# A change to a kernel

A Trainium2 kernel in raw Bass. Each change is traced through the code before it is run; then its result is given, and at the end why.

## The inputs

From the reference program:

~~~python
kernel_name = 'mk_vit_tower_cls_d2_tok_img512_r4_858d69'
~~~

The reference program's inputs, by name, type and shape:

~~~text
x: float32 [4, 3, 224, 224]
cls_tok: float32 [1, 1, 128]
L0_tok_W: float32 [128, 48]
L0_tok_b: float32 [128]
L0_tok_cls: float32 [1, 1, 128]
L0_attn_ln_g: float32 [128]
L0_attn_ln_b: float32 [128]
L0_attn_W_in: float32 [512, 128]
L0_attn_conv_w: float32 [256, 1, 4]
L0_attn_conv_b: float32 [256]
L0_attn_W_B: float32 [16, 256]
L0_attn_W_C: float32 [16, 256]
L0_attn_W_dt: float32 [256, 256]
L0_attn_b_dt: float32 [256]
L0_attn_log_A: float32 [256, 16]
L0_attn_W_out: float32 [128, 256]
L0_ffn_Wr: float32 [128, 8]
L0_ffn_W1: float32 [8, 128, 512]
L0_ffn_b1: float32 [8, 512]
L0_ffn_W2: float32 [8, 512, 128]
L0_ffn_b2: float32 [8, 128]
L1_attn_w_qkv: float32 [384, 128]
L1_attn_w_proj: float32 [128, 128]
L1_attn_b_proj: float32 [128]
L1_ffn_ln_scale: float32 [128]
L1_ffn_ln_bias: float32 [128]
L1_ffn_shared_in_w: float32 [512, 128]
L1_ffn_shared_out_w: float32 [128, 256]
L1_ffn_shared_out_b: float32 [128]
L1_ffn_expert_in_w: float32 [512, 128]
L1_ffn_expert_out_weight: float32 [8, 128, 256]
L1_ffn_expert_out_bias: float32 [8, 128]
L1_ffn_group_gate_w: float32 [2, 128]
L1_ffn_expert_gate_w: float32 [8, 128]
L1_ffn_group_bias: float32 [2]
L1_ffn_expert_bias: float32 [8]
~~~

## The kernel

This version passes the check below. Parts that the changes do not touch are left out, as marked.

~~~python
from contextlib import ExitStack
import numpy as np
import concourse.bass as bass
from concourse import mybir
from concourse.alu_op_type import AluOpType as ALU
F32 = mybir.dt.float32
BF16 = mybir.dt.bfloat16
I32 = mybir.dt.int32
U32 = mybir.dt.uint32
ACT = mybir.ActivationFunctionType
AX = mybir.AxisListType
ds = bass.ds
P = 128
# ... lines 14 to 16 left out
NS = 16
KC = 4
PV = 48
NPATCH = 3136
T = NPATCH + 2
NTOK = BATCH * T
W = 448
W0 = W + 2
# ... lines 25 to 36 left out
SPAN = 785
NLG = 16 * SPAN
def need(eng, sem, value):
    if isinstance(value, int) and value <= 0:
        return
    eng.wait_ge(sem, value)
# ... lines 43 to 61 left out
        for use, bank, kind in WORK_ORDER:
# ... lines 63 to 67 left out
def build(nc, a, out, upto="C", debug=None):
    debug = debug or {}
    with ExitStack() as ctx:
        def sb(name, shape, dt=F32):
            return ctx.enter_context(nc.sbuf_tensor(name, shape, dt))
        def ps(name, shape, dt=F32):
            return ctx.enter_context(nc.psum_tensor(name, shape, dt))
        def sem(name):
# ... lines 76 to 125 left out
def phase_a(nc, ctx, mem, a, h_rows, n_rows, logits, progs):
    def sb(name, shape, dt=F32):
        return mem.enter_context(nc.sbuf_tensor("a_" + name, shape, dt))
    def ps(name, shape, dt=F32):
        return mem.enter_context(nc.psum_tensor("a_" + name, shape, dt))
    def sem(name):
# ... lines 132 to 141 left out
    btok, cls2, gain, bias = cols[:, 0:1], cols[:, 1:3], cols[:, 3:4], cols[:, 4:5]
# ... lines 143 to 149 left out
    eps_cols = sb("eps_cols", [P, 2])
# ... lines 151 to 189 left out
    s_weights, s_const, s_neg_a = sem("weights"), sem("const"), sem("neg_a")
    s_patches = [sem(f"patches{s}") for s in range(2)]
    s_full = [sem(f"full{i}") for i in range(2)]
    s_free = [sem(f"free{i}") for i in range(2)]
    s_sq, s_l1, s_r1, s_r12, s_n1, s_hn, s_xn = map(sem, ("sq", "l1", "r1", "r12", "n1", "hn", "xn"))
    s_tail, s_bch, s_cf, s_bcm, s_bc, s_c_rows = map(sem, ("tail", "bch", "cf", "bcm", "bc", "c_rows"))
    s_abs, s_spe, s_spl, s_spu, s_spd, s_spm, s_dt, s_dtx = map(
        sem, ("abs", "spe", "spl", "spu", "spd", "spm", "dt", "dtx"))
    s_b, s_da, s_dbx, s_scan, s_hc, s_sum = map(sem, ("b", "da", "dbx", "scan", "hc", "sum"))
    s_cs = [sem(f"cs{s}") for s in range(2)]
    s_yz, s_sq2, s_r2 = map(sem, ("yz", "sq2", "r2"))
    s_lg_out, s_th_out, s_tn_out, s_end = sem("lg_out"), sem("th_out"), sem("tn_out"), sem("end")
# ... lines 202 to 204 left out
    def tile_of(use, g):
        return work[nth[use, g.i][0]]
    def result(eng, use, g):
        bank, n = nth[use, g.i]
        eng.wait_ge(s_full[bank], n + 1)
        return s_free[bank]
    def taken(eng, use, g):
        bank, n = nth[use, g.i]
        eng.wait_ge(s_free[bank], n + 1)
    def sync(sp):
# ... lines 215 to 227 left out
        def store_rows(g, tile, rows, done):
            base = g.image * RB
            if g.first:
                sp.dma_start(rows[base + T:base + T + SHIFT, :], tile[0:SHIFT, 0:D]).then_inc(done, 16)
# ... lines 232 to 239 left out
        for rows in (h_rows, n_rows):
            for b in range(BATCH):
                sp.dma_start(rows[b * RB + T + SHIFT:(b + 1) * RB + SHIFT, :], zero_rows[:]).then_inc(s_end, 16)
            sp.dma_start(rows[0:SHIFT, :], zero_rows[0:SHIFT, :]).then_inc(s_end, 16)
        sp.dma_start(logits[:, NTOK:NLG], least[:]).then_inc(s_end, 16)
        for q, p, r in turns:
# ... lines 246 to 260 left out
            if r:
                taken(sp, "logit", r)
                sp.dma_start(logits[:, r.image * T + r.at:r.image * T + r.at + r.w], lg[:, 0:r.w]).then_inc(s_lg_out, 16)
                taken(sp, "trn", r)
                store_rows(r, tn, n_rows, s_tn_out)
    def tensor(pe):
# ... lines 267 to 272 left out
        def spread(g, n):
            if n == 0:
                pe.wait_ge(s_bc, g.i + 1)
            need(pe, s_dbx, g.i * NS + n)
            pe.matmul(b_bank[:, 0:g.w], sel[:, n, :], bc[g.slot][:, 0:g.w], start=True, stop=True).then_inc(s_b, 1)
# ... lines 278 to 366 left out
    def scalar(act):
# ... lines 368 to 370 left out
        act.activation(neg_a[:], log_a, ACT.Exp).then_inc(s_neg_a, 1)
        act.copy(xn[:, 0:KC - 1], zeros[:]).then_inc(s_tail, 1)
        def decay(g, n):
# ... lines 374 to 376 left out
            for d in range(2):
                k = g.i * 2 * NS + 2 * n + d
                need(act, s_scan, k + 1 - DA_RING)
                act.activation(da[:, k % DA_RING, 0:g.w], dt[g.slot][:, d, 0:g.w], ACT.Exp,
                               scale=neg_a[:, d * NS + n:d * NS + n + 1]).then_inc(s_da, 1)
        for q, p, r in turns:
            for n in range(NS):
# ... lines 384 to 387 left out
                if p:
# ... lines 389 to 396 left out
                    if n == 1:
                        result(act, "cen", p)
                        act.activation(sq[:, 0:w], tile_of("cen", p)[:, 0:w], ACT.Square).then_inc(s_sq, 1)
                    if n == 2:
                        free = result(act, "var", p)
                        v = tile_of("var", p)[:, 0:w]
                        if p.i:
                            taken(act, "cen", chunk(p.i - 1))
                        act.activation(l1[:, 0:w], v, ACT.Ln, bias=eps_cols[:, 0:1]).then_inc(s_l1, 1)
                        act.activation(l12[:, 0:w], v, ACT.Ln, bias=eps_cols[:, 1:2]).then_inc(free, 1)
                        act.wait_ge(s_l1, p.i + 1)
                        act.activation(l1[:, 0:w], l1[:, 0:w], ACT.Exp, scale=-0.5).then_inc(s_r1, 1)
                        taken(act, "var", p)
                        act.activation(l12[:, 0:w], l12[:, 0:w], ACT.Exp, scale=-0.5).then_inc(s_r12, 1)
# ... lines 411 to 415 left out
                    if n == 6:
# ... lines 417 to 419 left out
                        for d in range(2):
                            free = result(act, f"xm{d}", p)
                            act.activation(xm[:, d, 0:w], tile_of(f"xm{d}", p)[:, 0:w], ACT.Silu,
                                           bias=conv_b[:, d:d + 1]).then_inc(free, 1)
# ... lines 424 to 428 left out
                    if n == 7:
                        act.copy(xn[:, 0:KC - 1], zeros[:] if p.c == NCH - 1 else xn[:, w:w + KC - 1]).then_inc(s_tail, 1)
                        result(act, "bc", p)
                        need(act, s_c_rows, 16 * p.i)
                        act.copy(cf[32:32 + NS, 0:w], tile_of("bc", p)[32:32 + NS, 0:w]).then_inc(s_cf, 1)
                        act.copy(bc[p.slot][:, 0:w], tile_of("bc", p)[:, 0:w]).then_inc(s_bch, 1)
                    if n in (7, 8):
# ... lines 436 to 438 left out
                        act.activation(spx[:, d, 0:w], tile_of(f"dt{d}", p)[:, 0:w], ACT.Identity,
                                       bias=dt_b[:, d:d + 1]).then_inc(free, 1)
                    if n == 8:
                        taken(act, "bc", p)
                        act.copy(bc[p.slot][64:128, 0:w], bcr[64:128, 0:w]).then_inc(s_bcm, 1)
                    if n == 9:
# ... lines 445 to 448 left out
                        act.activation(spe[:, :, 0:w], spe[:, :, 0:w], ACT.Exp, scale=-1.0).then_inc(s_spe, 1)
                    if n == 10:
                        act.wait_ge(s_spe, p.i + 1)
                        act.activation(spl[:, :, 0:w], spe[:, :, 0:w], ACT.Ln, bias=1.0).then_inc(s_spl, 1)
                if r:
                    w = r.w
                    if n == 3:
                        free = result(act, "out", r)
                        act.copy(h1[:, 0:w], tile_of("out", r)[:, 0:w]).then_inc(free, 1)
                    if n == 8:
                        result(act, "cen2", r)
                        act.activation(sq2[:, 0:w], tile_of("cen2", r)[:, 0:w], ACT.Square).then_inc(s_sq2, 1)
                    if n == 10:
# ... lines 462 to 465 left out
                        act.activation(l2[:, 0:w], l2[:, 0:w], ACT.Exp, scale=-0.5).then_inc(s_r2, 1)
                    for use, at, dst, done, outs in (("trh", 11, th, s_th_out, r.outs_before),
                                                     ("logit", 13, lg, s_lg_out, r.i),
                                                     ("trn", 14, tn, s_tn_out, r.outs_before)):
                        if n == at:
# ... lines 471 to 474 left out
                            if m == TT and r.cut > TT:
                                act.copy(dst[0:r.cut, 0:D], src[0:r.cut, 0:D])
                                act.copy(dst[0:m, D:wide], src[0:m, D:wide]).then_inc(free, 1)
                            else:
                                act.copy(dst[0:m, 0:wide], src[0:m, 0:wide]).then_inc(free, 1)
    def vector(dve):
# ... lines 481 to 492 left out
        dve.tensor_scalar(neg_a[:], neg_a[:], -1.0, None, ALU.mult).then_inc(s_neg_a, 1)
        def inject(g, n):
# ... lines 495 to 498 left out
            dve.tensor_tensor(dbx[:, (g.i * NS + n) % DBX_RING, :, 0:g.w], dtx[g.slot][:, :, 0:g.w],
                              b_bank[:, 0:g.w].unsqueeze(1).to_broadcast([P, 2, g.w]), ALU.mult).then_inc(s_dbx, 1)
        def scan(g, n, d):
# ... lines 502 to 508 left out
            dve.tensor_tensor_scan(h[:, n, d, 0:g.w], da[:, (g.i * 2 * NS + k) % DA_RING, 0:g.w],
                                   dbx[:, (g.i * NS + n) % DBX_RING, d, 0:g.w], state, ALU.mult, ALU.add).then_inc(s_scan, 1)
        for q, p, r in turns:
            for n in range(NS):
# ... lines 513 to 522 left out
                if p:
                    w = p.w
                    if n == 3:
                        x = tile_of("cen", p)[:, 0:w]
                        dve.wait_ge(s_r1, p.i + 1)
                        need(dve, s_hn, p.i)
                        dve.tensor_tensor(n1[:, 0:w], x, l1[:, 0:w], ALU.mult).then_inc(s_n1, 1)
                        dve.wait_ge(s_r12, p.i + 1)
                        dve.scalar_tensor_tensor(out=u[:, 0:w], in0=x, scalar=(1 + EPS) ** -0.5, in1=l12[:, 0:w],
                                                 op0=ALU.mult, op1=ALU.mult
                                                 ).then_inc(s_free[nth["cen", p.i][0]], 1)
                    if n == 8:
                        dve.wait_ge(s_bch, p.i + 1)
                        dve.tensor_tensor(bcr[64:128, 0:w], tile_of("bc", p)[64:128, 0:w], bc[p.slot][64:128, 0:w],
                                          ALU.subtract).then_inc(s_free[nth["bc", p.i][0]], 1)
                    if n == 9:
                        dve.wait_ge(s_bcm, p.i + 1)
                        dve.tensor_tensor(bc[p.slot][96:128, 0:w], bcr[96:128, 0:w], bc[p.slot][96:128, 0:w],
                                          ALU.subtract).then_inc(s_bc, 1)
# ... lines 542 to 551 left out
                if p and n == 10:
                    dve.wait_ge(s_spu, p.i + 1)
                    dve.scalar_tensor_tensor(out=yt[:, :, 0:p.w], in0=yt[:, :, 0:p.w], scalar=-1.0,
                                             in1=spe[:, :, 0:p.w], op0=ALU.add, op1=ALU.subtract).then_inc(s_spd, 1)
                if r and n == 11:
                    dve.wait_ge(s_r2, r.i + 1)
                    dve.tensor_tensor(n2[:, 0:r.w], tile_of("cen2", r)[:, 0:r.w], l2[:, 0:r.w], ALU.mult
                                      ).then_inc(s_free[nth["cen2", r.i][0]], 1)
# ... lines 560 to 592 left out
    progs.update(after_a=after_a, a_sync=sync, a_scalar=scalar, a_vector=vector, a_gpsimd=gpsimd, a_tensor=tensor)
def phase_b(nc, ctx, mem, a, h_rows, n_rows, logits, after_a, progs):
    def sb(name, shape, dt=F32):
        return mem.enter_context(nc.sbuf_tensor("b_" + name, shape, dt))
    def ps(name, shape, dt=F32):
        return mem.enter_context(nc.psum_tensor("b_" + name, shape, dt))
    def sem(name):
# ... lines 600 to 611 left out
    rank = sb("rank", [P, SPAN])
# ... lines 613 to 622 left out
    before = sb("before", [P, P])
# ... lines 624 to 626 left out
    small = sb("small", [P, 16])
# ... lines 628 to 652 left out
    s_in, s_dve, s_pe, s_act = sem("in"), sem("dve"), sem("pe"), sem("act")
    s_w = [sem(f"w{s}") for s in range(2)]
    s_lists, s_index = sem("lists"), sem("index")
    s_mine, s_gather, s_tr, s_xt, s_logit, s_wexp, s_hid_mm, s_hid, s_out_mm, s_og, s_scatter = (
        sem("mine"), [sem(f"gather{s}") for s in range(2)], sem("tr"), sem("xt"), sem("logit"), sem("wexp"),
        sem("hid_mm"), sem("hid"), sem("out_mm"), sem("og"), sem("scatter"))
# ... lines 659 to 675 left out
    def vector(dve):
# ... lines 677 to 682 left out
        dve.memset(small[:, 11:12], 0.0).then_inc(s_out_mm, 2 * TILES)
        dve.memset(small[:, 12:13], 0.0).then_inc(s_hid, 2)
        dve.memset(small[:, 13:14], 0.0).then_inc(s_og, 2)
# ... lines 686 to 778 left out
        for e in range(E0):
# ... lines 780 to 786 left out
            for i in range(TILES):
                dve.wait_ge(s_out_mm, e * TILES + (2 * TILES + i + 1))
                dve.tensor_scalar(og[s][i][:], p_o[i % 2][:, 0:D], wexp[s][:, i:i + 1], mine[s][:, 2:3],
                                  ALU.mult, ALU.mult).then_inc(s_og, 1)
    def scalar(act):
        act.wait_ge(s_dve, progs["n_negmax"])
        act.activation(tmp_a[:], x[:], ACT.Exp, bias=small[:, 1:2], accum_out=small[:, 2:3]).then_inc(s_act, 1)
        act.preload_act_table_set("gelu_and_others")
        with act.Fori(0, E0 // 2) as j:
            for s in range(2):
                e = j * 2 + s
                act.wait_ge(s_w[s], j * 64 + 64)
                for half in range(2):
                    for f in range(FT):
                        g = half * FT + f
                        act.wait_ge(s_hid_mm, e * 2 * FT + (g + 1))
                        act.activation(hid[:, f, half * 512:half * 512 + 512], p_h[f % 2][:], ACT.Gelu,
                                       bias=b1[s][:, f:f + 1]).then_inc(s_hid, 1)
                act.wait_ge(s_mine, e * 2 + 2)
                act.wait_ge(s_logit, e + 1)
                act.activation(wexp[s][:], p_l[:, 0:TILES], ACT.Exp, bias=mine[s][:, 1:2]).then_inc(s_wexp, 1)
                act.preload_act_table_set("gelu_and_others")
    def tensor(pe):
        pe.wait_ge(s_dve, progs["n_rowmax"])
        pe.matmul(p_small[0:1, 0:P], small[:, 0:1], ident[:], start=True, stop=True).then_inc(s_pe, 1)
# ... lines 812 to 814 left out
        pe.matmul(p_small[:, 129:130], group[:], small[:, 3:4], start=True, stop=True).then_inc(s_pe, 1)
# ... lines 816 to 819 left out
        pe.matmul(p_small[:, 129:130], group[:], small[:, 3:4], start=True, stop=True).then_inc(s_pe, 1)
        pe.matmul(p_small[:, 130:131], before[:], small[:, 4:5], start=True, stop=True).then_inc(s_pe, 1)
        pe.wait_ge(s_dve, progs["n_sel"])
        pe.matmul(p_small[:, 131:132], before[:], small[:, 5:6], start=True, stop=True).then_inc(s_pe, 1)
        pe.wait_ge(s_act, 1)
        pe.matmul(p_small[:, 132:133], group[:], small[:, 2:3], start=True, stop=True).then_inc(s_pe, 1)
# ... lines 826 to 861 left out
    def gpsimd(pool):
# ... lines 863 to 868 left out
        def scatter(e, s):
            need(pool, s_scatter, e * 16 * TILES)
# ... lines 871 to 879 left out
    progs.update(b_sync=sync, b_scalar=scalar, b_vector=vector, b_gpsimd=gpsimd, b_tensor=tensor)
    return lambda eng: eng.wait_ge(s_scatter, 16 * TILES * E0)
GT = 4
GW = GT * P
NG = BATCH * RPI // GW
NH, DH = 8, 16
E1, EG = 8, 4
# ... lines 887 to 898 stand in the diff
        yield [b + k if 0 <= b + k < NG else None for k in range(5)]
def bank_table():
    nth, done = {}, {}
    for turn in group_turns():
        at = dict(zip(STAGES, turn))
        for use, bank, stage in BANK_ORDER:
# ... lines 905 to 909 left out
def phase_c(nc, ctx, mem, a, h_rows, out, after_b, progs):
    def sb(name, shape, dt=F32):
        return mem.enter_context(nc.sbuf_tensor("c_" + name, shape, dt))
    def ps(name, shape, dt=F32):
        return mem.enter_context(nc.psum_tensor("c_" + name, shape, dt))
    def sem(name):
# ... lines 916 to 924 left out
    gate_b = sb("gate_b", [P, NGATE])
    bias9 = sb("bias9", [E1 + 1, D])
    cols = sb("cols", [P, 3])
    eps_cols = sb("eps_cols", [P, 2])
    picks = sb("picks", [P, E1])
    sel_e = sb("sel_e", [P, E1, P], BF16)
# ... lines 931 to 939 stand in the diff
    prod = [sb(f"prod{j}", [P, NH * NH * DH]) for j in range(GT)]
    score = sb("score", [P, GT * NH, NH])
    top = sb("top", [P, GT * NH])
    expo = sb("expo", [P, GT * NH, NH])
    denom = sb("denom", [P, GT * NH])
    prob = sb("prob", [P, GT * NH, NH])
    o = sb("o", [P, GT, D])
    ot = sb("ot", [P, 8, GT * 16])
    dealt = [sb(f"dealt{s}", [P, NH, GT * 16]) for s in range(2)]
    sq, lv, u = (sb(n, [P, GW]) for n in ("sq", "lv", "u"))
    h3 = [sb(f"h3{s}", [P, GW]) for s in range(3)]
    fl = [sb(f"fl{s}", [P, GW]) for s in range(2)]
    act_half = [sb(f"act_half{i}", [P, GW]) for i in range(2)]
    hid = [sb(f"hid{s}", [P, 4, GW]) for s in range(2)]
# ... lines 954 to 964 stand in the diff
        n = 1
        for v in shape:
            n *= v
        first = taken_cols[0]
        taken_cols[0] += n
        v = route[:, first:first + n]
        if len(shape) == 2:
            v = v.rearrange("p (a b) -> p a b", a=shape[0])
        if len(shape) == 3:
            v = v.rearrange("p (a b c) -> p a b c", a=shape[0], b=shape[1])
        return v
    gate0, in1, in0 = small(GT, 1), small(GT, 1), small(GT, 1)
# ... lines 977 to 983 stand in the diff
    gts = sb("gts", [P, GT, EG, EG])
    assert taken_cols[0] <= 512
    s_in, s_const = sem("in"), sem("const")
    s_x = [sem(f"x{s}") for s in range(3)]
# ... lines 988 to 994 stand in the diff
    s_route, s_gexp, s_c_b, s_c_r, s_c_m, s_comb, s_ex = map(
        sem, ("route", "gexp", "c_b", "c_r", "c_m", "comb", "ex"))
    LOADS = 13
    R_DIF, R_END = 8, 24
    nth = bank_table()
    turns = list(group_turns())
    def result(eng, use, c):
        bank, n = nth[use, c]
        eng.wait_ge(s_full[bank], n + 1)
        return s_free[bank]
    def taken(eng, use, c):
        bank, n = nth[use, c]
        eng.wait_ge(s_free[bank], n + 1)
    def tile_of(use, c):
        return banks[nth[use, c][0]]
    def sync(sp):
# ... lines 1011 to 1016 left out
        for X, U, N, A, L in turns:
            if L is not None:
                if L >= 3:
                    result(sp, "proj", L - 3)
                sp.dma_start(x[L % 3][:], h_rows[L * GW + SHIFT:(L + 1) * GW + SHIFT, :].rearrange(
                    "(j p) d -> p j d", p=P)).then_inc(s_x[L % 3], 16)
            if N is not None:
                s, k = N % 2, N // 2 + 1
                taken(sp, "o", N)
                sp.dma_start(heads[s], ot[:]).then_inc(s_heads[s], 16)
                sp.wait_ge(s_heads[s], k * 16)
                for j in range(8):
                    sp.dma_start(dealt[s][j * DH:(j + 1) * DH, :, :],
                                 heads[s][:, j, :].rearrange("(h d) c -> d h c", d=DH)).then_inc(s_dealt[s], 16)
            if X is not None:
                taken(sp, "acc", X)
                sp.dma_start(out[:, X * GW:(X + 1) * GW], res[X % 2][:]).then_inc(s_res[X % 2], 16)
        for s in range(2):
            sp.wait_ge(s_res[s], 16 * ((NG + 1 - s) // 2))
    def tensor(pe):
        def begin(use, c):
            bank, n = nth[use, c]
            need(pe, s_free[bank], n)
            return banks[bank]
# ... lines 1041 to 1044 left out
        for X, U, N, A, L in turns:
            def up(m):
                if U is not None:
                    if m == 0:
                        pe.wait_ge(s_fl, U + 1)
                    p = begin(f"up{m}", U)
                    end(f"up{m}", U, pe.matmul(p[:], w_up[:, m * P:(m + 1) * P], fl[U % 2][:], start=True, stop=True))
            def turn_n3():
                if A is not None:
                    p = begin("n3", A)
                    pe.wait_ge(s_n3, A + 1)
                    for j in range(GT):
                        mm = pe.transpose(p[:, j * P:(j + 1) * P], n3[:, j, :], ident[:])
                    end("n3", A, mm)
            def gates():
                if U is not None:
                    p = begin("gates", U)
                    for j in range(GT):
                        mm = pe.matmul(p[:, j * 16:j * 16 + NGATE], fl[U % 2][:, j * P:(j + 1) * P], w_gate[:],
                                       start=True, stop=True)
                    end("gates", U, mm)
            def turn_choice():
                if X is not None:
                    p = begin("trans", X)
                    pe.wait_ge(s_comb, X + 1)
                    for j in range(GT):
                        mm = pe.transpose(p[0:NC, j * P:(j + 1) * P], cc[:, j, 0:NC], ident[:])
                    end("trans", X, mm)
            def qkv_mm(j):
                if A is not None:
                    p = begin(f"qkv{j}", A)
                    taken(pe, "n3", A)
                    end(f"qkv{j}", A, pe.matmul(p[:, 0:3 * D], nt[:, j * P:(j + 1) * P], w_qkv[:], start=True,
                                                stop=True))
# ... lines 1079 to 1085 left out
            def shared():
                if X is not None:
                    p = begin("acc", X)
                    for k in range(2):
                        pe.matmul(p[:], w_so[:, k, :], hid[X % 2][:, k, :], start=(k == 0), stop=False)
                    pe.wait_ge(s_c_b, 2 * X + 2)
                    pe.matmul(p[:], bias9[:], c_t[:], start=False, stop=False)
            def spread(e):
# ... lines 1094 to 1100 stand in the diff
                    k = X * E1 + e
                    taken(pe, f"cb{e}", X)
                    p = tile_of("acc", X)
                    for i in range(2):
                        mm = pe.matmul(p[:], w_ex[:, i, e * D:(e + 1) * D], sc[:, k % SC_RING, i, :], start=False,
                                       stop=(e == E1 - 1 and i == 1))
                    if e == E1 - 1:
                        end("acc", X, mm)
                    else:
                        mm.then_inc(s_ex, 1)
            def project():
                if N is not None:
                    p = begin("proj", N)
# ... lines 1114 to 1120 left out
                    end("proj", N, mm)
            def center():
                if N is not None:
                    p = begin("cen", N)
                    end("cen", N, pe.matmul(p[:], cen_w[:], h3[N % 3][:], start=True, stop=True))
            def variance():
                if N is not None:
# ... lines 1128 to 1152 stand in the diff
            spread(3)
            project()
            expert(2)
            spread(4)
            center()
# ... lines 1158 to 1165 stand in the diff
            expert(7)
    def scalar(act):
        act.wait_ge(s_in, 16 * LOADS)
        act.wait_ge(s_const, 1)
        act.preload_act_table_set("natural_log_exp_and_others")
        for X, U, N, A, L in turns:
            def silu(i):
                if U is not None:
                    free = result(act, f"up{2 * i}", U)
                    if i >= 2:
                        taken(act, f"up{2 * i - 3}", U)
                    act.activation(act_half[i % 2][:], tile_of(f"up{2 * i}", U)[:], ACT.Silu).then_inc(free, 1)
            def qkv_copy(j):
                if A is not None:
# ... lines 1180 to 1189 stand in the diff
                if X:
# ... lines 1191 to 1226 stand in the diff
                taken(act, "var", N)
                act.activation(lv[:], lv[:], ACT.Exp, scale=-0.5).then_inc(s_r12, 1)
# ... lines 1229 to 1240 stand in the diff
        dve.memset(eps_cols[:, 0:1], EPS)
        dve.memset(cc[:], 0.0)
        dve.memset(eps_cols[:, 1:2], EPS * EPS / (1 + EPS)).then_inc(s_const, 1)
        dve.wait_ge(s_const, 1)
        dve.memset(cc[:, :, E1:E1 + 1], 1.0)
        dve.wait_ge(s_in, 16 * LOADS)
        dve.tensor_scalar(cen_w[:], ident[:], -1.0 / D, None, ALU.add)
        dve.tensor_copy(sel_e[:], picks[:].unsqueeze(2).to_broadcast([P, E1, P])).then_inc(s_const, 1)
        wide = [P, GT, EG]
        square = [P, GT, EG, EG]
        three = [P, GT, 3, EG]
        heads2 = [P, GT * NH, NH]
        for X, U, N, A, L in turns:
            steps = [0]
            def do(i):
                steps[0] += 1
                i.then_inc(s_route, 1)
                dve.wait_ge(s_route, U * R_END + steps[0])
            def stats_of():
                if L is not None:
                    dve.wait_ge(s_x[L % 3], (L // 3 + 1) * 16)
                    for j in range(GT):
                        i = dve.bn_stats(stats[:, j, :], x[L % 3][:, j, :])
                    i.then_inc(s_stats, 1)
                    dve.wait_ge(s_stats, L + 1)
                    dve.memset(marker[:], 0.0)
# ... lines 1267 to 1282 stand in the diff
                    free = result(dve, f"up{2 * i + 1}", U)
                    dve.tensor_tensor(hid[U % 2][:, i, :], act_half[i % 2][:], tile_of(f"up{2 * i + 1}", U)[:], ALU.mult
                                      ).then_inc(free, 1)
# ... lines 1286 to 1297 stand in the diff
                    free = result(dve, f"cb{e}", X)
                    if k >= SC_RING:
                        old = k - SC_RING
                        if old % E1 == E1 - 1:
                            result(dve, "acc", old // E1)
                        else:
                            dve.wait_ge(s_ex, old // E1 * (E1 - 1) + old % E1 + 1)
                    dve.tensor_tensor(sc[:, k % SC_RING, :, :], hid[X % 2][:, 2:4, :],
                                      tile_of(f"cb{e}", X)[:].unsqueeze(1).to_broadcast([P, 2, GW]), ALU.mult
                                      ).then_inc(free, 1)
            def finish():
                if X is not None:
                    free = result(dve, "acc", X)
                    if X >= 2:
                        dve.wait_ge(s_res[X % 2], (X // 2) * 16)
                    dve.tensor_tensor(res[X % 2][:], tile_of("acc", X)[:], h3[X % 3][:], ALU.add).then_inc(free, 1)
            def sum_scores(j):
                if A is not None:
                    dve.wait_ge(s_qk, A * GT + (j + 1))
                    dve.tensor_reduce(score[:, j * NH:(j + 1) * NH, :],
                                      prod[j][:].rearrange("p (h g d) -> p h g d", h=NH, g=NH), AX.X, ALU.add
                                      ).then_inc(s_score, 1)
            def less_top():
                if A is not None:
                    dve.wait_ge(s_score, A * GT + GT)
                    dve.tensor_reduce(top[:], score[:], AX.X, ALU.max).then_inc(s_top, 1)
                    dve.wait_ge(s_top, A + 1)
                    dve.tensor_tensor(score[:], score[:], top[:].unsqueeze(2).to_broadcast(heads2), ALU.subtract
                                      ).then_inc(s_dif, 1)
            def probs():
                if A is not None:
                    dve.wait_ge(s_exp, A + 1)
                    dve.tensor_reduce(denom[:], expo[:], AX.X, ALU.add).then_inc(s_den, 1)
                    dve.wait_ge(s_den, A + 1)
                    dve.reciprocal(denom[:], denom[:]).then_inc(s_inv, 1)
                    dve.wait_ge(s_inv, A + 1)
                    dve.tensor_tensor(prob[:], expo[:], denom[:].unsqueeze(2).to_broadcast(heads2), ALU.mult
                                      ).then_inc(s_prob, 1)
            def sum_values(c, j):
                if c is not None:
                    dve.wait_ge(s_pv, c * GT + (j + 1))
                    if c:
                        result(dve, "o", c - 1)
                    dve.tensor_reduce(o[:, j, :], prod[j][:].rearrange("p (h g) -> p h g", g=NH), AX.X, ALU.add
                                      ).then_inc(s_o, 1)
            def rescale():
                if N is not None:
                    dve.wait_ge(s_r12, N + 1)
                    dve.scalar_tensor_tensor(out=u[:], in0=tile_of("cen", N)[:], scalar=(1 + EPS) ** -0.5, in1=lv[:],
                                             op0=ALU.mult, op1=ALU.mult).then_inc(s_free["M"], 1)
            def choose_group():
                free = result(dve, "gates", U)
                raw = tile_of("gates", U)[:, 0:GT * 16].rearrange("p (j k) -> p j k", k=16)
# ... lines 1351 to 1353 left out
                taken(dve, "gates", U)
                do(dve.tensor_tensor(in1, gate[:, :, 1:2], gate0, ALU.is_gt))
                do(dve.tensor_scalar(in0, in1, -1.0, 1.0, ALU.mult, ALU.add))
                do(dve.tensor_tensor(ea, gate[:, :, 2:2 + EG], in0.to_broadcast(wide), ALU.mult))
                do(dve.tensor_tensor(eb[:], gate[:, :, 2 + EG:2 + 2 * EG], in1.to_broadcast(wide), ALU.mult))
                do(dve.tensor_tensor(eown[:], ea, eb[:], ALU.add))
                do(dve.tensor_reduce(gmax, eown[:], AX.X, ALU.max))
                do(dve.tensor_tensor(esel, eown[:], gmax.unsqueeze(2).to_broadcast(wide), ALU.subtract))
            def choose_experts():
                dve.wait_ge(s_gexp, U + 1)
# ... lines 1364 to 1366 left out
                do(dve.tensor_tensor(ep[:], eexp[:], by_sum, ALU.mult))
                do(dve.tensor_tensor(ep_p, eexp[:], by_sum, ALU.mult))
# ... lines 1369 to 1372 left out
                do(dve.tensor_tensor(ge, ge, earlier[:], ALU.mult))
                do(dve.tensor_tensor(gts[:], gtt, later[:], ALU.mult))
                do(dve.tensor_tensor(ge, ge, gts[:], ALU.add))
                do(dve.tensor_reduce(rank, ge, AX.X, ALU.add))
                do(dve.tensor_scalar(sel[:], rank, 2.0, None, ALU.is_lt))
                do(dve.tensor_tensor(etop[:], ep_p, sel[:], ALU.mult))
# ... lines 1379 to 1381 left out
                do(dve.tensor_tensor(share[:], etop[:], tinv.unsqueeze(2).to_broadcast(wide), ALU.mult))
                if U:
                    result(dve, "trans", U - 1)
                for g, inside in enumerate((in0, in1)):
                    dve.tensor_tensor(cc[:, :, g * EG:(g + 1) * EG], sel[:], inside.to_broadcast(wide), ALU.mult)
                    copies = cc[:, :, 32:P].rearrange("p j (r k) -> p j r k", k=32)[:, :, :, g * EG:(g + 1) * EG]
# ... lines 1388 to 1425 stand in the diff
                taken(pool, f"qkv{j}", A)
                need(pool, s_o, A * GT + (j + 1 - GT))
                q, k = qkv[:, j, 0:D], qkv[:, j, D:2 * D]
                pool.tensor_tensor(prod[j][:].rearrange("p (h g d) -> p h g d", h=NH, g=NH),
                                   q.rearrange("p (h d) -> p h d", d=DH).unsqueeze(2).to_broadcast([P, NH, NH, DH]),
                                   k.rearrange("p (g d) -> p g d", d=DH).unsqueeze(1).to_broadcast([P, NH, NH, DH]),
                                   ALU.mult).then_inc(s_qk, 1)
            for j in range(GT) if A is not None else ():
                pool.wait_ge(s_prob, A + 1)
                v = qkv[:, j, 2 * D:3 * D]
                pool.tensor_tensor(prod[j][:].rearrange("p (h d g) -> p h d g", h=NH, g=NH),
                                   prob[:, j * NH:(j + 1) * NH, :].unsqueeze(2).to_broadcast([P, NH, DH, NH]),
                                   v.rearrange("p (g d) -> p d g", d=DH).unsqueeze(1).to_broadcast([P, NH, DH, NH]),
                                   ALU.mult).then_inc(s_pv, 1)
    progs.update(c_sync=sync, c_scalar=scalar, c_vector=vector, c_gpsimd=gpsimd, c_tensor=tensor)
def lay_out(i):
# ... lines 1442 to 1446 left out
    wbc = halves(np.concatenate([wb, z, wc, z, wb, z, wb, z], 0).T)
    cols = np.concatenate([
        f["L0_tok_b"][:, None], f["cls_tok"].reshape(D, 1), f["L0_tok_cls"].reshape(D, 1),
        f["L0_attn_ln_g"][:, None], f["L0_attn_ln_b"][:, None], f["L0_attn_conv_b"].reshape(2, P).T,
        f["L0_attn_b_dt"].reshape(2, P).T, halves(f["L0_attn_log_A"]).reshape(P, 2 * NS)], 1)
# ... lines 1452 to 1454 left out
    m = {"patches": x, "wtok": f["L0_tok_W"].T, "cols": cols, "w_in": f["L0_attn_W_in"].T,
         "ident": np.eye(P, dtype=np.float32), "picks": picks, "w_bc": wbc, "w_dt": halves(f["L0_attn_W_dt"].T),
         "taps": f["L0_attn_conv_w"].reshape(DI, KC).T,
         "w_out": halves(f["L0_attn_W_out"].T), "w_r": f["L0_ffn_Wr"]}
    part, col = np.arange(P)[:, None], np.arange(SPAN)[None, :]
    token = np.minimum(part % 16 * SPAN + col, NTOK - 1)
    image, t = token // T, token % T
    m["rows"] = (image * RB + np.where(t < SHIFT, t + T, t)).astype(np.int32)
# ... lines 1463 to 1473 left out
    m["w_qkv"] = f["L1_attn_w_qkv"].T
    m["w_proj"] = f["L1_attn_w_proj"].T
    pairs = lambda v: v.reshape(2, 2, P, D).transpose(1, 0, 2, 3).reshape(4 * P, D)
    m["w_up"] = np.concatenate([pairs(f["L1_ffn_shared_in_w"]), pairs(f["L1_ffn_expert_in_w"])], 0).T
    m["w_so"] = halves(f["L1_ffn_shared_out_w"].T)
    m["w_ex"] = halves(f["L1_ffn_expert_out_weight"].transpose(2, 0, 1).reshape(HF, E1 * D))
    m["w_gate"] = np.concatenate([f["L1_ffn_group_gate_w"], f["L1_ffn_expert_gate_w"]], 0).T
# ... lines 1481 to 1483 left out
    e = np.arange(EG)
    m["earlier"] = np.broadcast_to(e[None, :] < e[:, None], (P, GT, EG, EG)).astype(np.float32)
# ... lines 1486 to 1502 left out
~~~

## The check

Each version is built for the chip and then run in the instruction-level simulator with its race detector on. The run must end, and the outputs must be finite and agree with the reference within bounds. A version can fail by a data race, a semaphore race, a deadlock, NaN or inf, wrong values, a read of memory that it has not written, or a refusal by the build. The simulator fills memory that was never written with NaN and refuses most reads of bytes that still belong to an earlier tile.

## Change 1, to the kernel above

~~~diff
--- before.py
+++ after.py
@@ -887,12 +887,12 @@
 HF = 256
 NGATE = 2 + E1
 NC = 104
-BANK_ORDER = (("up0", "W0", "U"), ("up1", "W1", "U"), ("n3", "T", "A"), ("gates", "R", "U"), ("trans", "T", "X"),
-              ("up2", "W0", "U"), ("up3", "W1", "U"), ("qkv0", "Q", "A"), ("o", "T", "N"),
-              ("up4", "W0", "U"), ("up5", "W1", "U"), ("qkv1", "Q", "A"), ("acc", "ACC", "X"), ("cb0", "CB", "X"),
-              ("up6", "W0", "U"), ("up7", "W1", "U"), ("qkv2", "Q", "A"), ("cb1", "CB", "X"), ("qkv3", "Q", "A"),
-              ("cb2", "CB", "X"), ("cb3", "CB", "X"), ("proj", "M", "N"), ("cb4", "CB", "X"), ("cen", "M", "N"),
-              ("cb5", "CB", "X"), ("var", "T", "N"), ("cb6", "CB", "X"), ("cb7", "CB", "X"))
+BANK_ORDER = (("n3", "T", "A"), ("up0", "W0", "U"), ("up1", "W1", "U"), ("trans", "M", "X"), ("qkv0", "T", "A"),
+              ("gates", "R", "U"), ("up2", "W0", "U"), ("up3", "W1", "U"), ("qkv1", "T", "A"), ("o", "T", "N"),
+              ("acc", "ACC", "X"), ("qkv2", "T", "A"), ("up4", "W0", "U"), ("up5", "W1", "U"), ("qkv3", "T", "A"),
+              ("cb0", "CB0", "X"), ("cb1", "CB1", "X"), ("up6", "W0", "U"), ("up7", "W1", "U"), ("cb2", "CB0", "X"),
+              ("cb3", "CB1", "X"), ("proj", "M", "N"), ("cb4", "CB0", "X"), ("cen", "M", "N"), ("cb5", "CB1", "X"),
+              ("cb6", "CB0", "X"), ("var", "T", "N"), ("cb7", "CB1", "X"))
 STAGES = ("X", "U", "N", "A", "L")
 def group_turns():
     for b in range(-4, NG):
@@ -931,9 +931,9 @@
     earlier = sb("earlier", [P, GT, EG, EG])
     later = sb("later", [P, GT, EG, EG])
     x = [sb(f"x{s}", [P, GT, D]) for s in range(3)]
-    stats, mv = sb("stats", [P, GT, 6]), sb("mv", [P, GT, 2])
+    stats = sb("stats", [P, GT, 6])
     marker = sb("marker", [1, 1])
-    lnv, rstd = sb("lnv", [P, GT]), sb("rstd", [P, GT])
+    lnv, rstd, shift = (sb(n, [P, GT]) for n in ("lnv", "rstd", "shift"))
     n3 = sb("n3", [P, GT, D])
     nt = sb("nt", [P, GW])
     qkv = sb("qkv", [P, GT, 3 * D])
@@ -954,11 +954,10 @@
     cc = sb("cc", [P, GT, P])
     c_t = sb("c_t", [E1 + 1, GW])
     c_b = sb("c_b", [P, GW], BF16)
-    c_r = sb("c_r", [P, GW])
     sc = sb("sc", [P, SC_RING, 2, GW])
     res = [sb(f"res{s}", [P, GW]) for s in range(2)]
     heads = [nc.dram_tensor(f"heads{s}", [P, 8, GT * 16], F32, kind="Internal").ap() for s in range(2)]
-    banks = {n: ps("p_" + n, [P, 512]) for n in ("T", "Q", "R", "M", "W0", "W1", "ACC", "CB")}
+    banks = {n: ps("p_" + n, [P, 512]) for n in ("T", "R", "M", "W0", "W1", "ACC", "CB0", "CB1")}
     route = banks["R"]
     taken_cols = [64]
     def small(*shape):
@@ -977,7 +976,7 @@
     ea, esel, ep_p = (small(GT, EG) for _ in range(3))
     gmax, gsum, ginv, tsum, tinv = (small(GT) for _ in range(5))
     ge, gtt = small(GT, EG, EG), small(GT, EG, EG)
-    rank = small(GT, EG)
+    rank, mv = small(GT, EG), small(GT, 2)
     gate = sb("gate", [P, GT, NGATE])
     eb, eown, eexp, ep, sel, etop, share = (sb(n, [P, GT, EG]) for n in ("eb", "eown", "eexp", "ep", "sel", "etop",
                                                                           "share"))
@@ -988,7 +987,7 @@
     s_heads, s_dealt, s_res = ([sem(f"{n}{s}") for s in range(2)] for n in ("heads", "dealt", "res"))
     s_full = {n: sem("full_" + n) for n in banks}
     s_free = {n: sem("free_" + n) for n in banks}
-    s_stats, s_mv, s_lnv, s_rstd, s_n3 = map(sem, ("stats", "mv", "lnv", "rstd", "n3"))
+    s_stats, s_mv, s_lnv, s_rstd, s_shift, s_n3 = map(sem, ("stats", "mv", "lnv", "rstd", "shift", "n3"))
     s_qk, s_score, s_top, s_dif, s_exp, s_den, s_inv, s_prob, s_pv, s_o = map(
         sem, ("qk", "score", "top", "dif", "exp", "den", "inv", "prob", "pv", "o"))
     s_sq, s_lv, s_r12, s_fl = map(sem, ("sq", "lv", "r12", "fl"))
@@ -1094,7 +1093,7 @@
                 if X is not None:
                     p = begin(f"cb{e}", X)
                     if e == 0:
-                        pe.wait_ge(s_c_r, X + 1)
+                        taken(pe, "trans", X)
                     end(f"cb{e}", X, pe.matmul(p[:], sel_e[0:NC, e, :], c_b[0:NC, :], start=True, stop=True))
             def expert(e):
                 if X is not None:
@@ -1128,25 +1127,25 @@
                     p = begin("var", N)
                     pe.wait_ge(s_sq, N + 1)
                     end("var", N, pe.matmul(p[:], mean_w[:], sq[:], start=True, stop=True))
+            turn_n3()
             up(0)
             up(1)
-            turn_n3()
+            turn_choice()
+            qkv_mm(0)
             gates()
-            turn_choice()
             up(2)
             up(3)
-            qkv_mm(0)
+            qkv_mm(1)
             turn_o()
+            shared()
+            qkv_mm(2)
             up(4)
             up(5)
-            qkv_mm(1)
-            shared()
+            qkv_mm(3)
             spread(0)
+            spread(1)
             up(6)
             up(7)
-            qkv_mm(2)
-            spread(1)
-            qkv_mm(3)
             expert(0)
             spread(2)
             expert(1)
@@ -1158,8 +1157,8 @@
             expert(3)
             spread(5)
             expert(4)
+            spread(6)
             variance()
-            spread(6)
             expert(5)
             spread(7)
             expert(6)
@@ -1180,10 +1179,10 @@
                     free = result(act, f"qkv{j}", A)
                     need(act, s_pv, A * GT)
                     act.copy(qkv[:, j, :], tile_of(f"qkv{j}", A)[:, 0:3 * D]).then_inc(free, 1)
-            silu(0)
             if A is not None:
                 free = result(act, "n3", A)
                 act.copy(nt[:], tile_of("n3", A)[:]).then_inc(free, 1)
+            silu(0)
             if X is not None:
                 p = tile_of("trans", X)
                 result(act, "trans", X)
@@ -1191,36 +1190,50 @@
                     result(act, "cb7", X - 1)
                 act.copy(c_b[0:NC, :], p[0:NC, :]).then_inc(s_c_b, 1)
                 act.copy(c_t[:], p[0:E1 + 1, :]).then_inc(s_c_b, 1)
+            qkv_copy(0)
+            if X is not None:
+                act.wait_ge(s_c_r, X + 1)
+                act.copy(c_b[64:NC, :], tile_of("trans", X)[64:NC, :]).then_inc(s_c_m, 1)
             silu(1)
-            if X is not None:
-                taken(act, "trans", X)
-                act.copy(c_b[64:NC, :], c_r[64:NC, :]).then_inc(s_c_m, 1)
-            qkv_copy(0)
+            qkv_copy(1)
             if N is not None:
                 free = result(act, "o", N)
                 if N:
                     act.wait_ge(s_heads[1 - N % 2], ((N - 1) // 2 + 1) * 16)
                 act.copy(ot[:].rearrange("p j c -> p c j"), tile_of("o", N)[:].rearrange("p (c j) -> p c j", j=8)
                          ).then_inc(free, 1)
+            qkv_copy(2)
             silu(2)
-            qkv_copy(1)
+            qkv_copy(3)
             silu(3)
-            qkv_copy(2)
-            qkv_copy(3)
             if U is not None:
                 act.preload_act_table_set("natural_log_exp_and_others")
                 act.wait_ge(s_route, U * R_END + R_DIF)
                 act.activation(eexp[:], esel, ACT.Exp).then_inc(s_gexp, 1)
+            if A is not None:
+                act.wait_ge(s_dif, A + 1)
+                act.activation(expo[:], score[:], ACT.Exp, scale=DH ** -0.5).then_inc(s_exp, 1)
             if N is not None:
                 free = result(act, "proj", N)
                 if N >= 3:
                     taken(act, "acc", N - 3)
                 act.activation(h3[N % 3][:], tile_of("proj", N)[:], ACT.Identity, bias=cols[:, 0:1]).then_inc(free, 1)
+            if L is not None:
+                act.wait_ge(s_mv, L + 1)
+                act.activation(lnv[:], mv[:, :, 1], ACT.Ln, bias=eps_cols[:, 0:1]).then_inc(s_lnv, 1)
+                act.wait_ge(s_lnv, L + 1)
+                act.activation(rstd[:], lnv[:], ACT.Exp, scale=-0.5).then_inc(s_rstd, 1)
+            if N is not None:
                 result(act, "cen", N)
                 act.activation(sq[:], tile_of("cen", N)[:], ACT.Square).then_inc(s_sq, 1)
-            if A is not None:
-                act.wait_ge(s_dif, A + 1)
-                act.activation(expo[:], score[:], ACT.Exp, scale=DH ** -0.5).then_inc(s_exp, 1)
+            if L is not None:
+                act.wait_ge(s_shift, L + 1)
+                if L:
+                    result(act, "n3", L - 1)
+                for j in range(GT):
+                    i = act.activation(n3[:, j, :], x[L % 3][:, j, :], ACT.Identity, scale=rstd[:, j:j + 1],
+                                       bias=shift[:, j:j + 1])
+                i.then_inc(s_n3, 1)
             if N is not None:
                 free = result(act, "var", N)
                 act.activation(lv[:], tile_of("var", N)[:], ACT.Ln, bias=eps_cols[:, 1:2]).then_inc(free, 1)
@@ -1229,12 +1242,6 @@
                 taken(act, "cen", N)
                 act.activation(fl[N % 2][:], u[:], ACT.Identity, scale=cols[:, 1:2], bias=cols[:, 2:3]
                                ).then_inc(s_fl, 1)
-            if L is not None:
-                act.wait_ge(s_mv, L + 1)
-                act.activation(lnv[:], mv[:, :, 1], ACT.Ln, bias=eps_cols[:, 0:1]).then_inc(s_lnv, 1)
-                act.wait_ge(s_lnv, L + 1)
-                act.activation(rstd[:], lnv[:], ACT.Exp, scale=-0.5).then_inc(s_rstd, 1)
-            if N is not None:
                 act.preload_act_table_set("silu_and_others")
     def vector(dve):
         dve.memset(mean_w[:], 1.0 / D)
@@ -1267,16 +1274,13 @@
                     for j in range(GT):
                         i = dve.bn_aggr(mv[:, j, :], stats[:, j, :])
                     i.then_inc(s_mv, 1)
-            def norm():
+            def less_mean():
                 if L is not None:
                     dve.wait_ge(s_rstd, L + 1)
                     dve.wait_ge(s_mv, L + 1)
-                    if L:
-                        result(dve, "n3", L - 1)
-                    for j in range(GT):
-                        i = dve.tensor_scalar(n3[:, j, :], x[L % 3][:, j, :], mv[:, j, 0:1], rstd[:, j:j + 1],
-                                              ALU.subtract, ALU.mult)
-                    i.then_inc(s_n3, 1)
+                    need(dve, s_n3, L)
+                    dve.scalar_tensor_tensor(out=shift[:], in0=mv[:, :, 0], scalar=-1.0, in1=rstd[:], op0=ALU.mult,
+                                             op1=ALU.mult).then_inc(s_shift, 1)
             def hidden(i):
                 if U is not None:
                     taken(dve, f"up{2 * i}", U)
@@ -1286,12 +1290,13 @@
             def split_mid():
                 if X is not None:
                     dve.wait_ge(s_c_b, 2 * X + 2)
-                    dve.tensor_tensor(c_r[64:NC, :], tile_of("trans", X)[64:NC, :], c_b[64:NC, :], ALU.subtract
-                                      ).then_inc(s_free["T"], 1)
+                    p = tile_of("trans", X)
+                    dve.tensor_tensor(p[64:NC, :], p[64:NC, :], c_b[64:NC, :], ALU.subtract).then_inc(s_c_r, 1)
             def split_low():
                 if X is not None:
                     dve.wait_ge(s_c_m, X + 1)
-                    dve.tensor_tensor(c_b[96:NC, :], c_r[96:NC, :], c_b[96:NC, :], ALU.subtract).then_inc(s_c_r, 1)
+                    dve.tensor_tensor(c_b[96:NC, :], tile_of("trans", X)[96:NC, :], c_b[96:NC, :], ALU.subtract
+                                      ).then_inc(s_free["M"], 1)
             def scale(e):
                 if X is not None:
                     k = X * E1 + e
@@ -1388,38 +1393,38 @@
                     i = dve.tensor_tensor(
                         copies, share[:].unsqueeze(2).to_broadcast(three), inside.unsqueeze(3).to_broadcast(three), ALU.mult)
                 i.then_inc(s_comb, 1)
-            sum_values(N, 2)
+            sum_values(N, 3)
             hidden(0)
-            sum_values(N, 3)
+            split_mid()
             hidden(1)
-            split_mid()
             if U is not None:
                 choose_group()
             split_low()
             hidden(2)
+            sum_scores(0)
             hidden(3)
+            sum_scores(1)
             scale(0)
+            scale(1)
+            sum_scores(2)
+            scale(2)
+            sum_scores(3)
+            less_top()
+            scale(3)
+            stats_of()
+            probs()
+            scale(4)
+            less_mean()
+            scale(5)
+            scale(6)
+            rescale()
+            scale(7)
             if U is not None:
                 choose_experts()
-            scale(1)
-            sum_scores(0)
-            scale(2)
-            sum_scores(1)
-            scale(3)
-            sum_scores(2)
-            sum_scores(3)
-            less_top()
-            scale(4)
-            probs()
-            scale(5)
-            rescale()
-            scale(6)
-            stats_of()
-            scale(7)
-            norm()
             sum_values(A, 0)
+            sum_values(A, 1)
             finish()
-            sum_values(A, 1)
+            sum_values(A, 2)
     def gpsimd(pool):
         for X, U, N, A, L in turns:
             for j in range(GT) if A is not None else ():
~~~

### Trace

1. The diff, in its order.
 - `BANK_ORDER`: bank Q goes, CB splits into CB0/CB1. `qkv*` moves to T and `trans` to M.
 - `mv` leaves SBUF for `small(GT, 2)`, inside bank R. `shift` and `s_shift` are new, `c_r` is gone.
 - `spread(0)` waits for `trans` freed instead of `s_c_r`.
 - PE, ACT and DVE turn orders change.
 - ACT rereads `trans` for `c_b[64:NC]`. The n3 normalisation moves to ACT as `x*rstd + shift`. The silu table preload now closes the N block.
 - DVE: `less_mean` replaces `norm`, `split_mid` writes PSUM in place, and `split_low` frees M. `choose_experts` moves after `scale(7)`. `sum_values(A, 2)` joins the turn's end, leaving j=3 for the next turn.

2. Do PE calls match the bank table? PE order: n3, up0, up1, trans, qkv0, gates, up2, up3, qkv1, o, acc, qkv2, up4, up5, qkv3, cb0, cb1, up6, up7, cb2, cb3, proj, cb4, cen, cb5, cb6, var, cb7. That is `BANK_ORDER` exactly. T holds n3, qkv0, qkv1, o, qkv2, qkv3, var. M holds trans, proj, cen. Eight banks of `[P, 512]` fp32 are 8 × 2 KiB, all of PSUM. SBUF shrinks by `c_r` (2048 bytes) and `mv`, and gains 16 bytes for `shift`.

3. Is every use freed once? n3, qkv, o and var are freed by ACT with `then_inc(free, 1)`. M is freed by `split_low`, the ACT `proj` activation, and `rescale`. With all stages present, M gains 3 a turn, and each successor begins only at the predecessor's count, so the increments are ordered.

4. The split of `trans`. ACT writes `c_b[0:NC]` and `c_t`, giving `s_c_b` 2X+2. DVE waits for it, then `p[64:NC] - c_b[64:NC]` goes back to `p`. ACT waits `s_c_r >= X + 1`, rereads, and increments `s_c_m`. DVE waits for that before `split_low`. Each DVE op has one PSUM input, and the only PSUM write is fp32, so both are legal. ACT and DVE never hold M together. `taken(pe, "trans", X)` covers the last `c_b` write. Overwriting `c_b` next turn waits `result(act, "cb7", X - 1)`, the last reader. Closed.

5. Bank R columns. The scratch starts at 64: 12 for gate0/in1/in0 give 76, 48 give 124, 20 give 144, 128 give 272, rank 16 gives 288, mv 8 gives 296. That is under 512, and gates use columns below 64. Their `start=True` clears bits, not data, by the Trainium skill's PSUM page.

6. Can gates(U+1) meet `choose_experts(U)`, which now follows `rescale`? `s_fl` alone no longer orders them. But `turn_choice` now precedes `gates`, and waits `s_comb >= X + 1` with X of the new turn equal to the old U. `i.then_inc(s_comb, 1)` ends `choose_experts`. For X=0, U=1 the wait is for 1, given after group 0's routing. On the first U turn X is None, and there is no earlier routing. Closed by that wait.

7. Can gates meet the `mv` accesses? In one turn, `choose_group` waits for gates full before `stats_of`. Across turns gates follow `s_fl`, and ACT reaches `fl` after its own waits on `s_lnv` (mv read by ACT) and `s_shift` (mv read by DVE). Gates exist next turn only if N existed this turn. Closed.

8. Can ACT and DVE meet in R? ACT reads `esel` in `eexp`; DVE writes `mv` in `stats_of`. Formerly the first DVE touch of R after `esel` was behind `dve.wait_ge(s_gexp, U + 1)`. Now `stats_of` comes earlier. The DVE waits between include `s_c_m`, the silu frees up to silu(3), `s_qk`, cb fills and `s_x`; the others, on up fills, `s_ex`, acc full and DVE's own increments, reach no later on ACT. The latest of these on ACT is silu(3) or qkv3, both before `eexp`. `s_exp` is waited for only in `probs`, after `stats_of`. So no semaphore orders `eexp` before `bn_aggr`. The bytes are disjoint (esel within 76..123, mv 288..295), but the bank and quadrants are shared, and the Trainium skill's PSUM page makes simultaneous access a collision.

9. How near do they come? After silu(3), ACT loads a table (about 1.3 µs, plus a drain) and reads 16 elements. DVE, after `hidden(3)`, runs three reductions of 1024 elements, four scales of 1024, `less_top` and `bn_stats`. At 0.96 GHz one element a cycle, each 1024 costs above 1 µs, so some 8 µs lie between. `eexp`'s route wait is already met, since `choose_group` is earlier on DVE. An overlap in time is very unlikely; a detector demanding a bank-level order would still flag it.

10. The norm chain. `s_x` → stats → `s_mv` → ACT lnv → `s_lnv` → rstd → `s_rstd` → `less_mean` → `s_shift` → ACT n3. The ACT read of its own `rstd` is covered through `s_shift`, and the `x` landing through `s_mv`. Rewriting `shift` waits `need(dve, s_n3, L)`. Rewriting n3 waits `result(act, "n3", L - 1)`. Refilling `x` waits for proj(L-3), which lies downstream of n3(L-3). `(x - m)*r = x*r - m*r`, so the values hold.

11. Deadlock, middle turn. PE qkv2 needs o freed by ACT; ACT needs only o full and older head DMAs. PE o needs `sum_values(N, 3)`, first on DVE. up3 needs `hidden(0)`, up5 `hidden(1)`, up7 `hidden(2)`, all reachable. `less_top` needs pool products from qkv3; ACT copies qkv3 before waiting `s_dif`. DVE `scale(3)` needs cb3, ahead of `project` on PE. `scale(4)` needs cb4 after `project`, whose inputs came through sync. `less_mean` needs rstd, which ACT does before waiting for cen. `rescale` needs var; PE reaches it after expert(4), which needs `scale(4)`. `choose_experts` needs only `s_gexp` and trans, both past.

12. First and last turns. b=-4: only L=0, with the natural-log table from the start. b=-3: A=0 takes `expo` under the same table. b=-2: N=0 ends with the silu preload. b=-1: U=0 silus, then the log table before `expo` and Ln. b=NG-1: only X. At A=0, `sum_values(0, 0..2)` then, next turn with N=0, j=3; `s_o` counts 1..4. Pool's `need(pool, s_o, A * GT + (j + 1 - GT))` for A=1, j=3 asks for 4, met by the opening call. Closed.

13. Other reused buffers. `hid[U%2]` is rewritten after `finish` waited for acc(X-1). `prob` is rewritten after all four `s_pv` of the previous group. `nt` is rewritten after qkv3 of the previous group was copied. The out-of-place `cc` writes wait `result(dve, "trans", U - 1)`.

14. Weighing. Counts, order, values and progress hold. The riskiest new access is `mv` in bank R: against PE it is closed by `s_comb`, `s_fl` and `s_shift`. Against ACT's `esel` read it is separated by bytes and by a long stretch of DVE work, but by no semaphore. The forecast is a pass, with a bank conflict on R as the chief alternative.

Verdict before the run: it passes the check (chance of passing: 70 in 100).

### Result

The version failed with a data race.

~~~text
PsumBankConflict: PSUM bank conflict (core 0): DVE WRITE(c_p_R) and the earlier Activation READ(c_p_R) both use PSUM bank 1, partitions 0-31, and nothing orders them: the earlier instruction is Activation instruction #1786 and engine DVE is only synchronized with Activation instructions through #1785.
Prior Instruction I-14636 : ACT Activation wait:S[c_route]>=8 out=[dt.float32@c_eexp_set:[[16, 128], [1, 16]]] in=[dt.float32@c_p_R_set+92:[[512, 128], [1, 16]], 0, 1, 0] func=ActivationFunctionType.Exp  update:S[c_gexp]++1
Current Instruction I-7243 : DVE BNStatsAggregate out=[dt.float32@c_p_R_set+288:[[512, 128], [1, 2]]] in=[dt.float32@c_stats_set:[[24, 128], [1, 6]]] 
~~~

## Trying a fix

Step 8 found this: Activation #1786 is the `eexp` read of bank R, the DVE instruction is `bn_aggr` writing `mv` at 288, and DVE is synchronized only through #1785. Waiting for `s_gexp` before `bn_aggr` supplies the missing order and keeps `mv` in R.

~~~diff
--- before.py
+++ after.py
@@ -1272,4 +1272,6 @@
                     dve.wait_ge(s_stats, L + 1)
                     dve.memset(marker[:], 0.0)
+                    if U is not None:
+                        dve.wait_ge(s_gexp, U + 1)
                     for j in range(GT):
                         i = dve.bn_aggr(mv[:, j, :], stats[:, j, :])
~~~

`s_gexp` reaches U + 1 when `eexp` completes, so `bn_aggr` then follows the ACT read. ACT reaches `eexp` after silu(3) and the qkv copies, whose DVE inputs precede `stats_of`, so no cycle appears. No count or space changes. ACT's later `mv` read follows `s_mv`, and DVE's next touch of R follows `s_rstd`. What remains is a second fault that the first one hid, such as an order in T or M. Chance of passing: 85 in 100.

The patched version passed the check.

The run confirms that a wait on `s_gexp` before `bn_aggr` cures the conflict, and the check found no second fault behind it; the patched version was not run on a chip. The order is the one needed, since every turn with both U and L has this pair. It gives up the overlap of `bn_aggr` with the `eexp` read. The wait in `choose_experts` is still needed where N, A and L are all None.

## Why change 1 failed

The deciding rule comes from the message, and the Trainium skill's PSUM page agrees: two engines on one bank and quadrant need an order, whichever bytes they touch. Before the change `mv` lay in SBUF, so DVE next touched R after `esel` behind the wait in `choose_experts`.

On a chip the skill page gives `PSUM_COLLISION` and wrong data if the accesses overlap in time. By the trace's estimate DVE has some 8 µs of work in between, so overlap is unlikely, yet nothing excludes it (not run).

The trace in hindsight. Step 8 found the exact pair and wrote "no semaphore orders `eexp` before `bn_aggr`". Steps 9 and 14 then set it aside, and step 14's statement that order holds was false for this pair. Step 9 replaced the missing order with a duration estimate, although it also said that a bank-level detector "would still flag it". The estimate does not fit the failing turn either. The message's wait for 8 is `U * R_END + R_DIF` with U=0, so b=-1 and X is None: the four scales that it counts do not run, and about half of the 8 µs is missing.

The check runs with a race detector, and its list of failures includes a data race, which is how this PSUM bank conflict was reported. Elapsed time is no order, and the skill page cited in step 8 says that disjoint columns of one bank still collide. The absence, between `choose_group` and `stats_of`, of any DVE wait that reaches past the ACT read therefore settled the verdict as a failure. The patched version adds just that wait.

Step 7 checked `mv` only against the gates matmuls, so its "Closed" did not cover ACT's `esel` read.

To carry over. When a buffer moves into a PSUM bank that another engine reads or writes, name the semaphore wait, or the chain of waits, that orders each cross-engine pair on that bank and quadrant. Disjoint columns or a long stretch of work in between do not count as that order.
